# A change to a kernel

A Trainium2 kernel in raw Bass. Each change is traced through the code before it is run; then its result is given, and at the end why.

## The inputs

From the reference program:

~~~python
kernel_name = 'mk_adj_resnorm_d4_adj_64_d46c98'
~~~

The reference program's inputs, by name, type and shape:

~~~text
x: float32 [3327, 64]
adj: float32 [3327, 3327]
L0_gnn_W: float32 [64, 128]
L1_gnn_weight: float32 [64, 64]
L1_gnn_bias: float32 [64]
L2_gnn_W: float32 [128, 64]
L2_gnn_b: float32 [64]
L3_gnn_weight: float32 [64, 64]
L3_gnn_bias: float32 [64]
~~~

## The kernel

This version passes the check below. Parts that the changes do not touch are left out, as marked.

~~~python
import concourse.bass as bass
from concourse import mybir
from contextlib import ExitStack
import numpy as np
P = 128
N = 3327
NT = (N + P - 1) // P
NPAD = NT * P
C = 64
CA = C + 1
CW = 4
W = CW * P
CHUNKS = [(t, min(CW, NT - t)) for t in range(0, NT, CW)]
NC = len(CHUNKS)
NQ = NT // 2
SPLIT = 3
MAX_NEIGH = 100
LN_EPS = 1e-5
MIN_NORM = 1e-15
TANH_CLIP = 1.0 - 1e-05
LN_FLOOR = 1e-18
AB = W // CA
NB1 = (NT + AB - 1) // AB
OFF_ID, OFF_TRI, OFF_W0, OFF_W2 = 0, P, 2 * P, 2 * P + C
OFF_B1, OFF_B2, OFF_B3 = OFF_W2 + C, OFF_W2 + 2 * C, OFF_W2 + 3 * C
OFF_W1, OFF_W3 = OFF_B3 + C, OFF_B3 + 2 * C
NPAR = OFF_W3 + C
KG = C + 2
RING = 8
MR = 8
SR = 3
WR = 4
def adj_resnorm_program(nc, adjT, xin, params, out):
    f32, bf16 = mybir.dt.float32, mybir.dt.bfloat16
    u8, i16 = mybir.dt.uint8, mybir.dt.int16
    ALU, ACT, AX = mybir.AluOpType, mybir.ActivationFunctionType, mybir.AxisListType.X
    PAIRS = [(J, I, min(CW, NT - I)) for J in range(NT) for I in range(J, NT, CW)]
    NP_ = len(PAIRS)
    STAGE_FIRST = {J: min(k for k, p in enumerate(PAIRS) if p[0] == J) for J in range(NT)}
    STAGE_LAST = {J: max(k for k, p in enumerate(PAIRS) if p[0] == J) for J in range(NT)}
    LOADS = [("c", c, q) for c in range(NC) for q in range(NQ)]
    L1_BASE = len(LOADS)
    LOADS += [("p", k, 0) for k in range(NP_)]
    L2_BASE = len(LOADS)
    LOADS += [("c", c, q) for c in range(NC) for q in range(NQ)]
    def lower(k):
        return 1 if PAIRS[k][0] == PAIRS[k][1] else 0
# ... lines 48 to 51 left out
    HUSE = [("s", 0), ("s", 1)]
# ... lines 53 to 57 left out
    HB = {use: 6 + i % 2 for i, use in enumerate(HUSE)}
    ctx = ExitStack()
    with ctx:
        def sb(name, shape, dt=f32):
            return ctx.enter_context(nc.sbuf_tensor(name, shape, dt))
        def sem(name):
            return ctx.enter_context(nc.semaphore(name))
        def wait(eng, s, v):
            if v > 0:
                eng.wait_ge(s, v)
        par = sb("par", [P, NPAR])
        XA = sb("XA", [P, NT, CA])
        XB = sb("XB", [P, NT, CA])
        w8 = sb("w8", [P, NT, NPAD], u8)
        ring = sb("ring", [P, RING, 2 * W])
        gramM = sb("gramM", [KG, NPAD])
        gramF = sb("gramF", [P, NT, 2, KG])
        gramS = sb("gramS", [KG, SR, 2, P])
        scratch = sb("scratch", [P, 17, W])
        pb = sb("pb", [P, 2 * W + AB * P])
        tri = sb("tri", [P, P], bf16)
        neg = sb("neg", [P, P], bf16)
        s3 = (gramF[:, :, :, :].rearrange("p t a k -> p (t a k)")[:, 0:NT * SPLIT * C // 2].bitcast(bf16)
              .rearrange("p (t s c) -> p t s c", s=SPLIT, c=C))
        small = sb("small", [P, 16, NT])
        cst = sb("cst", [P, 4])
        PS = ctx.enter_context(nc.psum_tensor("PS", [P, 8, W], f32))
        ident = par[:, OFF_ID:OFF_ID + P]
        b_all = lambda off, nt: par[:, off:off + C].unsqueeze(1).to_broadcast([P, nt, C])
        deg, dcl, rdeg0, rdeg2, x2, Bv, coef, Bc, n2, nrm, mean, var, std, rstd, sdot, Av = (
# ... lines 88 to 95 left out
        ktb = [scratch[:, i, :] for i in (15, 16)]
        maskb = [scratch[:, i, :].bitcast(bf16).rearrange("p (j w) -> p j w", j=2) for i in range(3)]
        runb = [scratch[:, 3 + i // 2, (i % 2) * W // 2:(i % 2 + 1) * W // 2].bitcast(bf16) for i in range(MR)]
        WB = NT * P // 2
        wide = [scratch[:, :, :].rearrange("p a w -> p (a w)")[:, i * WB:(i + 1) * WB].bitcast(i16)
                .rearrange("p (j w) -> p j w", j=NT) for i in range(WR)]
        widebf = [scratch[:, :, :].rearrange("p a w -> p (a w)")[:, i * WB:(i + 1) * WB].bitcast(bf16)
                  .rearrange("p (j w) -> p j w", j=NT) for i in range(WR)]
        cat = pb[:, 0:W].rearrange("p (t c) -> p t c", c=2 * C)
        catT = pb[:, W:2 * W]
        yb = pb[:, 2 * W:2 * W + W // 2].rearrange("p (t c) -> p t c", c=C)
        sq = pb[:, 2 * W + W // 2:3 * W].rearrange("p (t c) -> p t c", c=C)
        rf = pb[:, 3 * W:3 * W + CW * KG].rearrange("p (t c) -> p t c", c=KG)
# ... lines 109 to 112 left out
        s_par, s_x, s_out = sem("s_par"), sem("s_x"), sem("s_out")
        s_ld = [sem(f"s_ld{i}") for i in range(RING)]
        s_cst = sem("s_cst")
        s_dve = sem("s_dve")
        s_mask, s_run, s_w8 = sem("s_mask"), sem("s_run"), sem("s_w8")
        S_ = {st: {n: sem(f"{n}{st}") for n in ("tile", "accread", "cat", "tp", "catT", "z", "var", "std", "new",
                                                 "xT", "xTc", "sup")} for st in (0, 2)}
        s_d2, s_D, s_relu, s_v, s_r, s_a, s_l, s_L, s_h, s_hT, s_kd, s_kt, s_agg = (
            sem("q_" + n) for n in ("d2", "D", "relu", "v", "r", "a", "l", "L", "h", "hT", "kd", "kt", "agg"))
        s_sT, s_sc, s_t, s_lv, s_go1 = sem("s_sT"), sem("s_sc"), sem("q_t"), sem("q_lv"), sem("s_go1")
# ... lines 123 to 125 left out
        block = ctx.enter_context(nc.Block())
        def bc(ap, nt, c=C):
            return ap.unsqueeze(2).to_broadcast([P, nt, c])
        slot = lambda n: ring[:, n % RING, :]
        WACT = [I for I in range(NT) if I % 3 == 2]
        WDVE = [I for I in range(NT) if I % 3 != 2]
        G3 = CHUNKS
        @block.sync
        def _(sp):
            sp.dma_start(par[:, :], params).then_inc(s_par, 16)
            sp.dma_start(XA[:, :, 0:C], xin).then_inc(s_x, 16)
            for n, (kind, k, q) in enumerate(LOADS):
                m = n - RING
                if m >= 0:
                    mk, mi, mq = LOADS[m]
                    if mk == "p":
                        wait(sp, s_kd, mi + 1)
                        wait(sp, s_kt, min(mi + 1, NP_ - 1))
                    elif m < L1_BASE:
                        wait(sp, s_mask, m + 1)
                        wait(sp, S_[0]["tile"], 2 * m + 2)
                    else:
                        wait(sp, S_[2]["tile"], 2 * (m - L2_BASE) + 2)
                if kind == "c":
                    I0, nt = CHUNKS[k]
                    J0 = NT - 2 - 2 * q
                    dst = slot(n).rearrange("p (j w) -> p j w", j=2)[:, :, 0:nt * P]
                    src = adjT[J0 * P:(J0 + 2) * P, I0 * P:(I0 + nt) * P].rearrange("(j p) w -> p j w", p=P)
                    sp.dma_start(dst, src).then_inc(s_ld[n % RING], 16)
                else:
                    J, I0, nt = PAIRS[k]
                    sp.dma_start(slot(n)[:, 0:nt * P],
                                 adjT[J * P:(J + 1) * P, I0 * P:(I0 + nt) * P]).then_inc(s_ld[n % RING], 16)
                    lo = lower(k)
                    if lo < nt:
                        dst = slot(n)[:, W + lo * P:W + nt * P].rearrange("p (b f) -> p b f", f=P)
                        src = adjT[(I0 + lo) * P:(I0 + nt) * P, J * P:(J + 1) * P].rearrange("(b p) f -> p b f", p=P)
                        sp.dma_start(dst, src).then_inc(s_ld[n % RING], 16)
            for g, (I0, nt) in enumerate(G3):
                wait(sp, s_o3, g + 1)
                sp.dma_start(out[:, I0:I0 + nt, :], XA[:, I0:I0 + nt, 0:C]).then_inc(s_out, 16)
            wait(sp, s_out, 16 * len(G3))
        def arrived(eng, n):
            wait(eng, s_ld[n % RING], ARRIVE[n])
        def tiles():
            for c in range(NC):
                for u in range(NT):
                    yield c * NT + u, c, u, NT - 1 - u
        @block.gpsimd
        def _(pool):
            nc.gpsimd.memset(neg[:, :], -1.0)
            nc.gpsimd.memset(cst[:, 0:1], LN_EPS)
            nc.gpsimd.memset(cst[:, 1:2], LN_FLOOR)
            nc.gpsimd.memset(cst[:, 2:3], -float(2 * P - MAX_NEIGH))
            nc.gpsimd.memset(XA[:, :, C:CA], 1.0).then_inc(s_cst, 1)
            for s in range(NP_ + 3):
                k = s - 1
                if 0 <= k < NP_:
                    w = PAIRS[k][2] * P
                    wait(pool, s_l, k + 1)
                    nc.gpsimd.tensor_tensor(lpb[k % 2][:, 0:w], lpb[k % 2][:, 0:w], lmb[k % 2][:, 0:w],
                                       ALU.subtract).then_inc(s_L, 1)
                k = s - 2
                if 0 <= k < NP_:
                    w = PAIRS[k][2] * P
                    wait(pool, s_h, k + 1)
                    arrived(pool, L1_BASE + k)
                    wait(pool, s_agg, k - 1)
                    nc.gpsimd.tensor_tensor(kdb[k % 2][:, 0:w], hb[k % 2][:, 0:w], slot(L1_BASE + k)[:, 0:w],
                                       ALU.mult).then_inc(s_kd, 1)
        @block.vector
        def _(dve):
            chain = [0]
            def link(ins):
                chain[0] += 1
                ins.then_inc(s_dve, 1)
                dve.wait_ge(s_dve, chain[0])
            v = nc.vector
            def norm_first(y, s, lo, hi, done):
                nt = hi - lo
                link(v.reduce_sum(mean[:, lo:hi], y, AX))
                link(v.tensor_scalar(mean[:, lo:hi], mean[:, lo:hi], 1.0 / C, None, ALU.mult))
                link(v.tensor_tensor(y, y, bc(mean[:, lo:hi], nt), ALU.subtract))
                link(v.tensor_tensor(s, y, y, ALU.mult))
                v.reduce_sum(var[:, lo:hi], s, AX).then_inc(done, 1)
            def norm_last(y, dst, lo, hi):
                link(v.reciprocal(rstd[:, lo:hi], std[:, lo:hi]))
                return v.tensor_tensor(dst, y, bc(rstd[:, lo:hi], hi - lo), ALU.mult)
            def post_a(st, c):
                I0, nt = CHUNKS[c]
                hi = I0 + nt
                q = S_[st]
                X = (XA if st == 0 else XA)[:, I0:hi, 0:C]
                wait(dve, q["tile"], (c + 1) * NT)
                if st == 0:
                    acc = PS[:, c % 2, 0:nt * CA].rearrange("p (t c) -> p t c", c=CA)
                    link(v.tensor_copy(deg[:, I0:hi].unsqueeze(2), acc[:, :, C:CA]))
                    link(v.tensor_scalar(rdeg0[:, I0:hi], deg[:, I0:hi], 1.0, None, ALU.add))
                    link(v.tensor_scalar(rdeg2[:, I0:hi], rdeg0[:, I0:hi], 1.0, None, ALU.max))
                    link(v.reciprocal(rdeg0[:, I0:hi], rdeg0[:, I0:hi]))
                    link(v.reciprocal(rdeg2[:, I0:hi], rdeg2[:, I0:hi]))
                    link(v.tensor_tensor(cat[:, 0:nt, C:2 * C], acc[:, :, 0:C], bc(rdeg0[:, I0:hi], nt), ALU.mult))
                else:
                    acc = PS[:, c % 2, 0:nt * C].rearrange("p (t c) -> p t c", c=C)
                    link(v.tensor_tensor(cat[:, 0:nt, C:2 * C], acc, X, ALU.add))
                    link(v.tensor_tensor(cat[:, 0:nt, C:2 * C], cat[:, 0:nt, C:2 * C], bc(rdeg2[:, I0:hi], nt), ALU.mult))
                v.tensor_copy(cat[:, 0:nt, 0:C], X).then_inc(q["cat"], 1)
            def post_b(st, c):
                I0, nt = CHUNKS[c]
                hi = I0 + nt
                q = S_[st]
                X = XA[:, I0:hi, 0:C]
                y, s = yb[:, 0:nt, :], sq[:, 0:nt, :]
                z = PS[:, 6, 0:nt * C].rearrange("p (t c) -> p t c", c=C)
                wait(dve, q["z"], c + 1)
                if st == 0:
                    link(v.tensor_tensor(y, z, X, ALU.add))
                else:
                    link(v.tensor_tensor(y, z, b_all(OFF_B2, nt), ALU.add))
                    link(v.tensor_scalar(y, y, 0.0, None, ALU.max))
                    link(v.tensor_tensor(s, y, y, ALU.mult))
                    v.reduce_sum(n2[:, I0:hi], s, AX).then_inc(s_n2, 1)
                    wait(dve, s_nrm, 1 + c + 1)
                    link(v.tensor_scalar(nrm[:, I0:hi], nrm[:, I0:hi], 1e-12, None, ALU.max))
                    link(v.reciprocal(nrm[:, I0:hi], nrm[:, I0:hi]))
                    link(v.tensor_tensor(y, y, bc(nrm[:, I0:hi], nt), ALU.mult))
                    link(v.tensor_tensor(y, y, X, ALU.add))
                norm_first(y, s, I0, hi, q["var"])
            def post_c(st, c):
# ... lines 255 to 258 left out
                new = XB[:, I0:hi, 0:C]
                wait(dve, q["std"], c + 1)
                if st == 2:
                    norm_last(y, new, I0, hi).then_inc(q["new"], 1)
                    return
                link(norm_last(y, new, I0, hi))
# ... lines 265 to 270 left out
                v.tensor_copy(rf[:, 0:nt, C:C + 1], x2c)
                v.memset(rf[:, 0:nt, C + 1:KG], 1.0).then_inc(q["new"], 1)
                for a in (0, 1):
                    v.tensor_scalar(gramF[:, I0:hi, a, 0:C], new, -2.0, None, ALU.mult)
# ... lines 275 to 277 left out
            def support(c):
                I0, nt = CHUNKS[c]
                wait(dve, S_[2]["sup"], c + 1)
                z = PS[:, 4, 0:nt * C].rearrange("p (t c) -> p t c", c=C)
                y, s = yb[:, 0:nt, :], sq[:, 0:nt, :]
                sc = float(2 ** (127 - MAX_NEIGH))
                link(v.tensor_scalar(y, z, sc, None, ALU.mult))
                link(v.tensor_copy(s3[:, I0:I0 + nt, 0, :], y))
                link(v.tensor_tensor(s, y, s3[:, I0:I0 + nt, 0, :], ALU.subtract))
                link(v.tensor_copy(s3[:, I0:I0 + nt, 1, :], s))
                v.tensor_tensor(s3[:, I0:I0 + nt, 2, :], s, s3[:, I0:I0 + nt, 1, :],
                                ALU.subtract).then_inc(s_x1, 1)
            wait(dve, s_par, 16)
            v.tensor_copy(tri[:, :], par[:, OFF_TRI:OFF_TRI + P]).then_inc(s_cst, 1)
            def hooks(st, c, q):
                if c < 0:
                    return
                if q == 1:
                    post_a(st, c)
                if q == 6:
                    post_b(st, c)
                if q == 7:
                    post_c(st, c)
                if q == 10 and st == 2:
                    support(c)
            def mask(g):
                c, q = divmod(g, NQ)
                w = CHUNKS[c][1] * P
                arrived(dve, g)
                wait(dve, S_[0]["tile"], 2 * (g - 3) + 2)
                v.tensor_scalar(maskb[g % 3][:, :, 0:w],
                                slot(g).rearrange("p (j w) -> p j w", j=2)[:, :, 0:w],
                                0.0, None, ALU.not_equal).then_inc(s_mask, 1)
            NG = NC * NQ
            mask(0)
            for g in range(NG):
                c, q = divmod(g, NQ)
                w = CHUNKS[c][1] * P
                if g + 1 < NG:
                    mask(g + 1)
                wait(dve, s_mask, g + 1)
                t = 2 * g
                m = maskb[g % 3]
# ... lines 321 to 323 left out
                else:
                    last = v.tensor_tensor(runb[(t + 2) % MR][:, 0:w], m[:, 1, 0:w], m[:, 0, 0:w], ALU.add)
                last.then_inc(s_run, 1)
                wait(dve, s_run, g + 1)
                hooks(0, c - 1, q)
            for q in range(NQ):
                hooks(0, NC - 1, q)
            link(v.tensor_scalar(dcl[:, :], deg[:, :], 1e-8, None, ALU.max))
# ... lines 332 to 334 left out
            link(v.tensor_tensor(coef[:, :], coef[:, :], dcl[:, :], ALU.mult))
            v.tensor_tensor(Bc[:, :], Bv[:, :], coef[:, :], ALU.mult).then_inc(s_go1, 1)
            for s in range(NP_ + 3):
                k = s - 1
                if 0 <= k < NP_:
                    w = PAIRS[k][2] * P
                    wait(dve, s_r, k + 1)
                    wait(dve, s_l, k - 1)
                    v.tensor_tensor(tb[k % 2][:, 0:w], d2b[k % 2][:, 0:w], rb[k % 3][:, 0:w], ALU.mult).then_inc(s_t, 1)
                    wait(dve, s_t, k + 1)
                    v.tensor_scalar(tb[k % 2][:, 0:w], tb[k % 2][:, 0:w], TANH_CLIP, None, ALU.min).then_inc(s_a, 1)
                k = s
                if k < NP_:
# ... lines 348 to 367 left out
            for b in range(NB1):
# ... lines 369 to 371 left out
                V, U = acc[:, :, 0:C], acc[:, :, C:CA]
                X = XB[:, lo:hi, 0:C]
# ... lines 374 to 389 left out
            Y = XA[:, :, 0:C]
# ... lines 391 to 402 left out
            def widen(I):
                wait(dve, s_l3, I - WR + 1)
                v.tensor_scalar(wide[I % WR], w8[:, :, I * P:(I + 1) * P], float(P), None,
                                ALU.mult).then_inc(s_wdv, 1)
# ... lines 407 to 413 left out
            for g, (I0, nt) in enumerate(G3):
# ... lines 415 to 428 left out
                wait(dve, s_sd3, g + 1)
                norm_last(y, XA[:, I0:hi, 0:C], I0, hi).then_inc(s_o3, 1)
        @block.scalar
        def _(act):
            a = nc.scalar
            def copy_catT(st, c):
                nt = CHUNKS[c][1]
                wait(act, S_[st]["tp"], c + 1)
                a.copy(catT[:, 0:nt * P], PS[:, 5, 0:nt * P]).then_inc(S_[st]["catT"], 1)
            def deviation(lo, hi, ready, n, done):
                wait(act, ready, n)
                a.activation(std[:, lo:hi], var[:, lo:hi], ACT.Sqrt, bias=cst[:, 0:1], scale=1.0 / C).then_inc(done, 1)
            def norm_std(st, c):
                I0, nt = CHUNKS[c]
                if st == 2:
                    wait(act, s_n2, 1 + c + 1)
                    a.activation(nrm[:, I0:I0 + nt], n2[:, I0:I0 + nt], ACT.Sqrt).then_inc(s_nrm, 1)
                deviation(I0, I0 + nt, S_[st]["var"], c + 1, S_[st]["std"])
            def copy_xT(st, c):
                I0, nt = CHUNKS[c]
                wait(act, S_[st]["xT"], c + 1)
                rows = KG if st == 0 else C
                a.copy(gramM[0:rows, I0 * P:(I0 + nt) * P], PS[0:rows, 7, 0:nt * P]).then_inc(S_[st]["xTc"], 1)
            def hooks(st, c, u):
                if c < 0:
                    return
                if u == 9:
                    copy_catT(st, c)
                if u == 14:
                    norm_std(st, c)
                if u == 20:
                    copy_xT(st, c)
            wait(act, s_cst, 2)
            for t, c, u, J in tiles():
                I0, nt = CHUNKS[c]
                wait(act, S_[0]["tile"], t + 1)
                a.activation(w8[:, J, I0 * P:(I0 + nt) * P], PS[:, 2 + t % 3, 0:nt * P], ACT.Relu,
                             bias=cst[:, 2:3]).then_inc(s_w8, 1)
                hooks(0, c - 1, u)
            for u in range(NT):
                hooks(0, NC - 1, u)
            def s_copy(J):
                wait(act, s_sT, J + 1)
                a.copy(gramS[:, J % SR, :, :].rearrange("k a p -> k (a p)"),
                       PS[0:KG, HB[("s", J)], 0:2 * P]).then_inc(s_sc, 1)
            s_copy(0)
            s_copy(1)
            for s in range(NP_ + 1):
                k = s
                if k < NP_:
                    w = PAIRS[k][2] * P
                    wait(act, s_d2, k + 1)
                    wait(act, s_a, k - 1)
                    a.activation(d2b[k % 2][:, 0:w], PS[:, 5, 0:w], ACT.Relu).then_inc(s_relu, 1)
                k = s - 1
                if 0 <= k:
                    w = PAIRS[k][2] * P
                    wait(act, s_a, k + 1)
                    wait(act, s_h, k - 1)
                    a.activation(lpb[k % 2][:, 0:w], tb[k % 2][:, 0:w], ACT.Ln, bias=1.0)
                    a.activation(lmb[k % 2][:, 0:w], tb[k % 2][:, 0:w], ACT.Ln, bias=1.0, scale=-1.0).then_inc(s_l, 1)
                k = s
                if k < NP_:
                    J = PAIRS[k][0]
                    w = PAIRS[k][2] * P
                    wait(act, s_v, k + 1)
                    a.activation(rb[k % 3][:, 0:w], rb[k % 3][:, 0:w], ACT.Ln, bias=cst[:, 1:2]).then_inc(s_lv, 1)
                    wait(act, s_lv, k + 1)
                    a.activation(rb[k % 3][:, 0:w], rb[k % 3][:, 0:w], ACT.Exp, scale=-0.5).then_inc(s_r, 1)
                    if STAGE_FIRST[J] == k and J + 2 < NT:
                        s_copy(J + 2)
            for b in range(NB1):
                lo, hi = b * AB, min(NT, b * AB + AB)
                nt = hi - lo
                for r in range(2):
                    i0, i1 = 4 * r, min(nt, 4 * r + 4)
                    wait(act, s_pT, 2 * b + r + 1)
                    a.copy(aggT[:, i0 * P:i1 * P], PS[0:C, b, 0:(i1 - i0) * P]).then_inc(s_pTc, 1)
            wait(act, s_n2, 1)
            a.activation(nrm[:, :], n2[:, :], ACT.Sqrt).then_inc(s_nrm, 1)
            wait(act, s_v1, 1)
            a.activation(sdot[:, :], nrm[:, :], ACT.Tanh).then_inc(s_th, 1)
            deviation(0, NT, s_v1, 2, s_sd1)
            def widen(I):
                wait(act, s_l3, I - WR + 1)
                a.activation(wide[I % WR], w8[:, :, I * P:(I + 1) * P], ACT.Copy, scale=float(P)).then_inc(s_wac, 1)
            wait(act, s_x1, 1)
            for I in WACT:
                if I < WR:
                    widen(I)
            for c in range(NC):
                for u in range(NT):
                    hooks(2, c, u)
            todo = [I for I in WACT if I >= WR]
            for g, (I0, nt) in enumerate(G3):
# ... lines 524 to 526 left out
        @block.tensor
        def _(pe):
            T = nc.tensor
            def transposes(st, c):
                nt = CHUNKS[c][1]
                wait(pe, S_[st]["cat"], c + 1)
                wait(pe, S_[st]["catT"], c)
                for i in range(nt):
                    last = T.transpose(PS[:, 5, i * P:(i + 1) * P], cat[:, i, :], ident)
                last.then_inc(S_[st]["tp"], 1)
            def project(st, c):
                nt = CHUNKS[c][1]
                wait(pe, S_[st]["catT"], c + 1)
                wait(pe, S_[st]["var"], c)
                off = OFF_W0 if st == 0 else OFF_W2
                for i in range(nt):
                    last = T.matmul(PS[:, 6, i * C:(i + 1) * C], catT[:, i * P:(i + 1) * P],
                                    par[:, off:off + C], start=True, stop=True)
                last.then_inc(S_[st]["z"], 1)
            def x_transposes(st, c):
                I0, nt = CHUNKS[c]
                wait(pe, S_[st]["new"], c + 1)
                wait(pe, S_[st]["xTc"], c)
                for i in range(nt):
                    src = rf[:, i, :] if st == 0 else XB[:, I0 + i, 0:C]
                    rows = KG if st == 0 else C
                    last = T.transpose(PS[0:rows, 7, i * P:(i + 1) * P], src, ident)
                last.then_inc(S_[st]["xT"], 1)
            def supports(c):
                I0, nt = CHUNKS[c]
                wait(pe, S_[2]["xTc"], c + 1)
                wait(pe, s_x1, 1 + c)
                for i in range(nt):
                    t = I0 + i
                    last = T.matmul(PS[:, 4, i * C:(i + 1) * C], gramM[0:C, t * P:(t + 1) * P],
                                    par[0:C, OFF_W3:OFF_W3 + C], start=True, stop=True)
                last.then_inc(S_[2]["sup"], 1)
            def hooks(st, c, u):
                if c < 0:
                    return
                if u == 7:
                    transposes(st, c)
                if u == 10:
                    project(st, c)
                if u == 17:
                    x_transposes(st, c)
                if u == 21 and st == 2:
                    supports(c)
            def stream(st, base):
                q = S_[st]
                ca = CA if st == 0 else C
                for t, c, u, J in tiles():
                    g, nt = t // 2, CHUNKS[c][1]
                    w = nt * P
                    jj = J % 2
                    arrived(pe, base + g)
                    if u == 0:
                        wait(pe, q["cat"], c - 1)
                    for i in range(nt):
                        last = T.matmul(PS[:, c % 2, i * ca:(i + 1) * ca],
                                        slot(base + g)[:, jj * W + i * P:jj * W + (i + 1) * P],
                                        XA[:, J, 0:ca], start=(u == 0 and i == 0), stop=(u == NT - 1),
                                        skip_group_check=True)
                    if st == 0:
                        bank = PS[:, 2 + t % 3, 0:w]
                        wait(pe, s_mask, g + 1)
                        wait(pe, s_w8, t - 2)
                        last = T.matmul(bank, tri[:, :], maskb[g % 3][:, jj, 0:w], start=True, stop=(u == 0))
                        if u == 1:
                            last = T.matmul(bank, neg[:, :], maskb[g % 3][:, 1, 0:w], start=False, stop=True)
                        elif u > 1:
                            wait(pe, s_run, g if u % 2 == 0 else g + 1)
                            last = T.matmul(bank, neg[:, :], runb[t % MR][:, 0:w], start=False, stop=True)
                    last.then_inc(q["tile"], 1)
                    hooks(st, c - 1, u)
                for u in range(NT):
                    hooks(st, NC - 1, u)
            wait(pe, s_par, 16)
            wait(pe, s_x, 16)
            wait(pe, s_cst, 2)
            stream(0, 0)
            def s_transposes(J):
                bank = HB[("s", J)]
                release(("s", J))
                wait(pe, s_sc, J - SR + 1)
                for v_ in (0, 1):
                    last = T.transpose(PS[0:KG, bank, v_ * P:(v_ + 1) * P], gramF[:, J, v_, :], ident)
                last.then_inc(s_sT, 1)
            def release(use):
                n = HUSE.index(use)
                if n >= 2:
                    kind, i = HUSE[n - 2]
                    wait(pe, s_sc if kind == "s" else s_kt, i + 1)
            def gram(k):
                J, I0, nt = PAIRS[k]
                w = nt * P
                if STAGE_FIRST[J] == k:
                    wait(pe, s_sc, J + 1)
                mv = gramM[:, I0 * P:I0 * P + w]
                wait(pe, s_relu, k)
                T.matmul(PS[:, 5, 0:w], gramS[:, J % SR, 1, :], mv, start=True, stop=True).then_inc(s_d2, 1)
                wait(pe, s_v, k)
                T.matmul(PS[:, 4, 0:w], gramS[:, J % SR, 0, :], mv, start=True, stop=True).then_inc(s_D, 1)
# ... lines 630 to 635 left out
            for s in range(NP_ + 3):
                if s < NP_:
                    J = PAIRS[s][0]
# ... lines 639 to 652 left out
                if 0 <= k < NP_:
# ... lines 654 to 656 left out
                    for i in range(nt):
                        I = I0 + i
# ... lines 659 to 683 left out
            stream(2, L2_BASE)
            wait(pe, s_x1, 1 + NC)
            for I in range(NT):
                if I in WACT:
# ... lines 688 to 696 left out
                                    s3[:, J, :, :].rearrange("p s c -> p (s c)"),
                                    start=(J == 0 and I % 2 == 0), stop=(J == NT - 1), skip_group_check=True)
                last.then_inc(s_l3, 1)
_INPUTS = ("adjT", "xin", "params")
def kernel(x, adj, L0_gnn_W, L1_gnn_weight, L1_gnn_bias, L2_gnn_W, L2_gnn_b, L3_gnn_weight, L3_gnn_bias):
    import concourse.bacc as bacc
    from concourse.bass_utils import run_bass_kernel_spmd
    pad = NPAD - N
    adjT = np.ascontiguousarray(np.pad(np.asarray(adj).T, ((0, pad), (0, pad))))
    xin = np.ascontiguousarray(np.pad(np.asarray(x), ((0, pad), (0, 0))).reshape(NT, P, C).transpose(1, 0, 2))
    tri = (2.0 * P * np.eye(P) - np.tril(np.ones((P, P)), -1)).astype(np.float32)
    rows = lambda b: np.broadcast_to(np.asarray(b), (P, C))
    tall = lambda w: np.pad(np.asarray(w), ((0, P - C), (0, 0)))
    params = np.ascontiguousarray(np.concatenate(
        [np.eye(P, dtype=np.float32), tri, np.asarray(L0_gnn_W).T, np.asarray(L2_gnn_W),
         rows(L1_gnn_bias), rows(L2_gnn_b), rows(L3_gnn_bias), tall(L1_gnn_weight), tall(L3_gnn_weight)], axis=1))
    arrays = {"adjT": adjT, "xin": xin, "params": params}
    nc = bacc.Bacc("TRN2", target_bir_lowering=False, num_devices=1)
    args = [nc.dram_tensor(n, arrays[n].shape, mybir.dt.float32, kind="ExternalInput").ap() for n in _INPUTS]
    out = nc.dram_tensor("out", (P, NT, C), mybir.dt.float32, kind="ExternalOutput").ap()
    adj_resnorm_program(nc, *args, out)
    r = run_bass_kernel_spmd(nc, [arrays], core_ids=[0])
    y = np.asarray(r.results[0]["out"])
    return np.ascontiguousarray(y.transpose(1, 0, 2).reshape(NPAD, C)[:N])
~~~

## The check

Each version is built for the chip and then run in the instruction-level simulator with its race detector on. The run must end, and the outputs must be finite and agree with the reference within bounds. A version can fail by a data race, a semaphore race, a deadlock, NaN or inf, wrong values, a read of memory that it has not written, or a refusal by the build. The simulator fills memory that was never written with NaN and refuses most reads of bytes that still belong to an earlier tile. The race detector takes semaphore waits and drains, with what follows from them, as order. Queue order serves between TensorE's matmuls and transposes, except in the row-tile case below; on another engine it does not order a compute instruction's write after an earlier compute instruction's read, whatever the distance. It also counts as data races, when nothing orders them, two engines on one PSUM bank and 32-partition quadrant, reads included; two matmuls from different row tiles of one tiling mode into one bank and quadrant; and two Pool instructions in which different Q7 cores both read or both write the same 16 partitions, the cores being counted from each operand's start partition. A wait on an engine's compute instruction covers its earlier compute instructions. Most reads of SBUF or PSUM bytes last written under another tensor's name are refused, padding included.

## Change 1, to the kernel above

~~~diff
--- before.py
+++ after.py
@@ -21,16 +21,16 @@
 LN_FLOOR = 1e-18
 AB = W // CA
 NB1 = (NT + AB - 1) // AB
-OFF_ID, OFF_TRI, OFF_W0, OFF_W2 = 0, P, 2 * P, 2 * P + C
-OFF_B1, OFF_B2, OFF_B3 = OFF_W2 + C, OFF_W2 + 2 * C, OFF_W2 + 3 * C
-OFF_W1, OFF_W3 = OFF_B3 + C, OFF_B3 + 2 * C
-NPAR = OFF_W3 + C
+OFF_ID, OFF_TRI = 0, P
+(OFF_W0X, OFF_W0N, OFF_W2X, OFF_W2N, OFF_B1, OFF_B2, OFF_B3, OFF_W1, OFF_W3,
+ NPAR) = (2 * P + i * C for i in range(10))
 KG = C + 2
+POOL_Q = 10
 RING = 8
 MR = 8
 SR = 3
 WR = 4
-def adj_resnorm_program(nc, adjT, xin, params, out):
+def adj_resnorm_program(nc, adjT, xin, xTin, params, out):
     f32, bf16 = mybir.dt.float32, mybir.dt.bfloat16
     u8, i16 = mybir.dt.uint8, mybir.dt.int16
     ALU, ACT, AX = mybir.AluOpType, mybir.ActivationFunctionType, mybir.AxisListType.X
@@ -81,6 +81,7 @@
               .rearrange("p (t s c) -> p t s c", s=SPLIT, c=C))
         small = sb("small", [P, 16, NT])
         cst = sb("cst", [P, 4])
+        one = cst[:, 3:4]
         PS = ctx.enter_context(nc.psum_tensor("PS", [P, 8, W], f32))
         ident = par[:, OFF_ID:OFF_ID + P]
         b_all = lambda off, nt: par[:, off:off + C].unsqueeze(1).to_broadcast([P, nt, C])
@@ -96,13 +97,14 @@
         ktb = [scratch[:, i, :] for i in (15, 16)]
         maskb = [scratch[:, i, :].bitcast(bf16).rearrange("p (j w) -> p j w", j=2) for i in range(3)]
         runb = [scratch[:, 3 + i // 2, (i % 2) * W // 2:(i % 2 + 1) * W // 2].bitcast(bf16) for i in range(MR)]
+        sum_pool = scratch[:, 7:9, :].rearrange("p a w -> p (a w)")
+        sum_dve = scratch[:, 9:11, :].rearrange("p a w -> p (a w)")
         WB = NT * P // 2
         wide = [scratch[:, :, :].rearrange("p a w -> p (a w)")[:, i * WB:(i + 1) * WB].bitcast(i16)
                 .rearrange("p (j w) -> p j w", j=NT) for i in range(WR)]
         widebf = [scratch[:, :, :].rearrange("p a w -> p (a w)")[:, i * WB:(i + 1) * WB].bitcast(bf16)
                   .rearrange("p (j w) -> p j w", j=NT) for i in range(WR)]
-        cat = pb[:, 0:W].rearrange("p (t c) -> p t c", c=2 * C)
-        catT = pb[:, W:2 * W]
+        accT = pb[:, 0:W]
         yb = pb[:, 2 * W:2 * W + W // 2].rearrange("p (t c) -> p t c", c=C)
         sq = pb[:, 2 * W + W // 2:3 * W].rearrange("p (t c) -> p t c", c=C)
         rf = pb[:, 3 * W:3 * W + CW * KG].rearrange("p (t c) -> p t c", c=KG)
@@ -114,9 +116,10 @@
         s_ld = [sem(f"s_ld{i}") for i in range(RING)]
         s_cst = sem("s_cst")
         s_dve = sem("s_dve")
-        s_mask, s_run, s_w8 = sem("s_mask"), sem("s_run"), sem("s_w8")
-        S_ = {st: {n: sem(f"{n}{st}") for n in ("tile", "accread", "cat", "tp", "catT", "z", "var", "std", "new",
-                                                 "xT", "xTc", "sup")} for st in (0, 2)}
+        s_mask, s_run, s_w8, s_cnt, s_sumd, s_sump, s_sum, s_xT2, s_xT2c = (
+            sem("s_" + n) for n in ("mask", "run", "w8", "cnt", "sumd", "sump", "sum", "xT2", "xT2c"))
+        S_ = {st: {n: sem(f"{n}{st}") for n in ("grp", "accT", "z", "var", "std", "new", "xT", "xTc",
+                                                 "sup")} for st in (0, 2)}
         s_d2, s_D, s_relu, s_v, s_r, s_a, s_l, s_L, s_h, s_hT, s_kd, s_kt, s_agg = (
             sem("q_" + n) for n in ("d2", "D", "relu", "v", "r", "a", "l", "L", "h", "hT", "kd", "kt", "agg"))
         s_sT, s_sc, s_t, s_lv, s_go1 = sem("s_sT"), sem("s_sc"), sem("q_t"), sem("q_lv"), sem("s_go1")
@@ -130,10 +133,16 @@
         WACT = [I for I in range(NT) if I % 3 == 2]
         WDVE = [I for I in range(NT) if I % 3 != 2]
         G3 = CHUNKS
+        def summed(g):
+            c, q = divmod(g, NQ)
+            if q < POOL_Q:
+                return s_sump, c * (POOL_Q - 1) + max(q, 1)
+            return s_sumd, c * (NQ - POOL_Q - 1) + max(q - POOL_Q, 1)
         @block.sync
         def _(sp):
             sp.dma_start(par[:, :], params).then_inc(s_par, 16)
             sp.dma_start(XA[:, :, 0:C], xin).then_inc(s_x, 16)
+            sp.dma_start(gramM[0:C, :], xTin).then_inc(s_x, 16)
             for n, (kind, k, q) in enumerate(LOADS):
                 m = n - RING
                 if m >= 0:
@@ -143,9 +152,10 @@
                         wait(sp, s_kt, min(mi + 1, NP_ - 1))
                     elif m < L1_BASE:
                         wait(sp, s_mask, m + 1)
-                        wait(sp, S_[0]["tile"], 2 * m + 2)
+                        wait(sp, S_[0]["grp"], m + 1)
+                        wait(sp, *summed(m))
                     else:
-                        wait(sp, S_[2]["tile"], 2 * (m - L2_BASE) + 2)
+                        wait(sp, S_[2]["grp"], m - L2_BASE + 1)
                 if kind == "c":
                     I0, nt = CHUNKS[k]
                     J0 = NT - 2 - 2 * q
@@ -177,7 +187,18 @@
             nc.gpsimd.memset(cst[:, 0:1], LN_EPS)
             nc.gpsimd.memset(cst[:, 1:2], LN_FLOOR)
             nc.gpsimd.memset(cst[:, 2:3], -float(2 * P - MAX_NEIGH))
-            nc.gpsimd.memset(XA[:, :, C:CA], 1.0).then_inc(s_cst, 1)
+            nc.gpsimd.memset(one, 1.0).then_inc(s_cst, 1)
+            for c in range(NC):
+                w = CHUNKS[c][1] * P
+                both = sum_pool[:, 0:2 * w]
+                load = lambda q: slot(c * NQ + q).rearrange("p (j w) -> p j w", j=2)[:, :, 0:w]
+                sums = both.rearrange("p (j w) -> p j w", j=2)
+                arrived(pool, c * NQ)
+                wait(pool, s_sum, c)
+                for q in range(1, POOL_Q):
+                    arrived(pool, c * NQ + q)
+                    nc.gpsimd.tensor_tensor(sums, load(0) if q == 1 else sums, load(q), ALU.add).then_inc(s_sump, 1)
+                    wait(pool, s_sump, c * (POOL_Q - 1) + q)
             for s in range(NP_ + 3):
                 k = s - 1
                 if 0 <= k < NP_:
@@ -211,37 +232,31 @@
             def norm_last(y, dst, lo, hi):
                 link(v.reciprocal(rstd[:, lo:hi], std[:, lo:hi]))
                 return v.tensor_tensor(dst, y, bc(rstd[:, lo:hi], hi - lo), ALU.mult)
-            def post_a(st, c):
+            def column_sums(c):
+                w = 2 * CHUNKS[c][1] * P
+                wait(dve, s_sump, (c + 1) * (POOL_Q - 1))
+                v.tensor_tensor(sum_dve[:, 0:w], sum_dve[:, 0:w], sum_pool[:, 0:w], ALU.add).then_inc(s_sum, 1)
+            def post_b(st, c):
                 I0, nt = CHUNKS[c]
                 hi = I0 + nt
                 q = S_[st]
-                X = (XA if st == 0 else XA)[:, I0:hi, 0:C]
-                wait(dve, q["tile"], (c + 1) * NT)
+                X = XA[:, I0:hi, 0:C]
+                y, s = yb[:, 0:nt, :], sq[:, 0:nt, :]
+                z = PS[:, 6, 0:nt * 2 * C].rearrange("p (t a c) -> p t a c", a=2, c=C)
+                wait(dve, q["z"], c + 1)
                 if st == 0:
-                    acc = PS[:, c % 2, 0:nt * CA].rearrange("p (t c) -> p t c", c=CA)
-                    link(v.tensor_copy(deg[:, I0:hi].unsqueeze(2), acc[:, :, C:CA]))
+                    link(v.tensor_copy(deg[:, I0:hi], PS[:, 5, 0:nt]))
                     link(v.tensor_scalar(rdeg0[:, I0:hi], deg[:, I0:hi], 1.0, None, ALU.add))
                     link(v.tensor_scalar(rdeg2[:, I0:hi], rdeg0[:, I0:hi], 1.0, None, ALU.max))
                     link(v.reciprocal(rdeg0[:, I0:hi], rdeg0[:, I0:hi]))
                     link(v.reciprocal(rdeg2[:, I0:hi], rdeg2[:, I0:hi]))
-                    link(v.tensor_tensor(cat[:, 0:nt, C:2 * C], acc[:, :, 0:C], bc(rdeg0[:, I0:hi], nt), ALU.mult))
+                    link(v.tensor_tensor(y, z[:, :, 0, :], bc(rdeg0[:, I0:hi], nt), ALU.mult))
+                    link(v.tensor_tensor(y, z[:, :, 1, :], y, ALU.add))
+                    link(v.tensor_tensor(y, y, X, ALU.add))
                 else:
-                    acc = PS[:, c % 2, 0:nt * C].rearrange("p (t c) -> p t c", c=C)
-                    link(v.tensor_tensor(cat[:, 0:nt, C:2 * C], acc, X, ALU.add))
-                    link(v.tensor_tensor(cat[:, 0:nt, C:2 * C], cat[:, 0:nt, C:2 * C], bc(rdeg2[:, I0:hi], nt), ALU.mult))
-                v.tensor_copy(cat[:, 0:nt, 0:C], X).then_inc(q["cat"], 1)
-            def post_b(st, c):
-                I0, nt = CHUNKS[c]
-                hi = I0 + nt
-                q = S_[st]
-                X = XA[:, I0:hi, 0:C]
-                y, s = yb[:, 0:nt, :], sq[:, 0:nt, :]
-                z = PS[:, 6, 0:nt * C].rearrange("p (t c) -> p t c", c=C)
-                wait(dve, q["z"], c + 1)
-                if st == 0:
-                    link(v.tensor_tensor(y, z, X, ALU.add))
-                else:
-                    link(v.tensor_tensor(y, z, b_all(OFF_B2, nt), ALU.add))
+                    link(v.tensor_tensor(y, z[:, :, 0, :], bc(rdeg2[:, I0:hi], nt), ALU.mult))
+                    link(v.tensor_tensor(y, z[:, :, 1, :], y, ALU.add))
+                    link(v.tensor_tensor(y, y, b_all(OFF_B2, nt), ALU.add))
                     link(v.tensor_scalar(y, y, 0.0, None, ALU.max))
                     link(v.tensor_tensor(s, y, y, ALU.mult))
                     v.reduce_sum(n2[:, I0:hi], s, AX).then_inc(s_n2, 1)
@@ -292,8 +307,8 @@
             def hooks(st, c, q):
                 if c < 0:
                     return
-                if q == 1:
-                    post_a(st, c)
+                if q == 0 and st == 0:
+                    column_sums(c)
                 if q == 6:
                     post_b(st, c)
                 if q == 7:
@@ -304,7 +319,7 @@
                 c, q = divmod(g, NQ)
                 w = CHUNKS[c][1] * P
                 arrived(dve, g)
-                wait(dve, S_[0]["tile"], 2 * (g - 3) + 2)
+                wait(dve, s_cnt, 2 * (g - 3) + 2)
                 v.tensor_scalar(maskb[g % 3][:, :, 0:w],
                                 slot(g).rearrange("p (j w) -> p j w", j=2)[:, :, 0:w],
                                 0.0, None, ALU.not_equal).then_inc(s_mask, 1)
@@ -325,6 +340,14 @@
                     last = v.tensor_tensor(runb[(t + 2) % MR][:, 0:w], m[:, 1, 0:w], m[:, 0, 0:w], ALU.add)
                 last.then_inc(s_run, 1)
                 wait(dve, s_run, g + 1)
+                if q > POOL_Q:
+                    sums = sum_dve[:, 0:2 * w].rearrange("p (j w) -> p j w", j=2)
+                    load = lambda q: slot(c * NQ + q).rearrange("p (j w) -> p j w", j=2)[:, :, 0:w]
+                    if q == POOL_Q + 1:
+                        wait(dve, S_[0]["z"], c)
+                    v.tensor_tensor(sums, load(POOL_Q) if q == POOL_Q + 1 else sums, load(q),
+                                    ALU.add).then_inc(s_sumd, 1)
+                    wait(dve, *summed(g))
                 hooks(0, c - 1, q)
             for q in range(NQ):
                 hooks(0, NC - 1, q)
@@ -431,10 +454,11 @@
         @block.scalar
         def _(act):
             a = nc.scalar
-            def copy_catT(st, c):
+            def copy_accT(st, c):
                 nt = CHUNKS[c][1]
-                wait(act, S_[st]["tp"], c + 1)
-                a.copy(catT[:, 0:nt * P], PS[:, 5, 0:nt * P]).then_inc(S_[st]["catT"], 1)
+                wait(act, S_[st]["grp"], (c + 1) * NQ)
+                wait(act, S_[st]["z"], c)
+                a.copy(accT[:, 0:nt * P], PS[:, c % 2, 0:nt * P]).then_inc(S_[st]["accT"], 1)
             def deviation(lo, hi, ready, n, done):
                 wait(act, ready, n)
                 a.activation(std[:, lo:hi], var[:, lo:hi], ACT.Sqrt, bias=cst[:, 0:1], scale=1.0 / C).then_inc(done, 1)
@@ -452,8 +476,8 @@
             def hooks(st, c, u):
                 if c < 0:
                     return
-                if u == 9:
-                    copy_catT(st, c)
+                if u == 3:
+                    copy_accT(st, c)
                 if u == 14:
                     norm_std(st, c)
                 if u == 20:
@@ -461,7 +485,7 @@
             wait(act, s_cst, 2)
             for t, c, u, J in tiles():
                 I0, nt = CHUNKS[c]
-                wait(act, S_[0]["tile"], t + 1)
+                wait(act, s_cnt, t + 1)
                 a.activation(w8[:, J, I0 * P:(I0 + nt) * P], PS[:, 2 + t % 3, 0:nt * P], ACT.Relu,
                              bias=cst[:, 2:3]).then_inc(s_w8, 1)
                 hooks(0, c - 1, u)
@@ -471,6 +495,7 @@
                 wait(act, s_sT, J + 1)
                 a.copy(gramS[:, J % SR, :, :].rearrange("k a p -> k (a p)"),
                        PS[0:KG, HB[("s", J)], 0:2 * P]).then_inc(s_sc, 1)
+            a.preload_act_table_set("natural_log_exp_and_others")
             s_copy(0)
             s_copy(1)
             for s in range(NP_ + 1):
@@ -517,6 +542,10 @@
                 if I < WR:
                     widen(I)
             for c in range(NC):
+                I0, nt = CHUNKS[c]
+                wait(act, s_xT2, c + 1)
+                a.copy(gramM[0:C, I0 * P:(I0 + nt) * P], PS[0:C, 7, 0:nt * P]).then_inc(s_xT2c, 1)
+            for c in range(NC):
                 for u in range(NT):
                     hooks(2, c, u)
             todo = [I for I in WACT if I >= WR]
@@ -527,21 +556,27 @@
         @block.tensor
         def _(pe):
             T = nc.tensor
-            def transposes(st, c):
-                nt = CHUNKS[c][1]
-                wait(pe, S_[st]["cat"], c + 1)
-                wait(pe, S_[st]["catT"], c)
+            def project(st, c):
+                I0, nt = CHUNKS[c]
+                WX, WN = (OFF_W0X, OFF_W0N) if st == 0 else (OFF_W2X, OFF_W2N)
+                wait(pe, S_[st]["accT"], c + 1)
+                wait(pe, S_[st]["var"], c)
                 for i in range(nt):
-                    last = T.transpose(PS[:, 5, i * P:(i + 1) * P], cat[:, i, :], ident)
-                last.then_inc(S_[st]["tp"], 1)
-            def project(st, c):
-                nt = CHUNKS[c][1]
-                wait(pe, S_[st]["catT"], c + 1)
-                wait(pe, S_[st]["var"], c)
-                off = OFF_W0 if st == 0 else OFF_W2
-                for i in range(nt):
-                    last = T.matmul(PS[:, 6, i * C:(i + 1) * C], catT[:, i * P:(i + 1) * P],
-                                    par[:, off:off + C], start=True, stop=True)
+                    o = i * 2 * C
+                    cols = slice((I0 + i) * P, (I0 + i + 1) * P)
+                    T.matmul(PS[:, 6, o:o + C], accT[:, i * P:(i + 1) * P], par[:, WN:WN + C],
+                             start=True, stop=(st == 0))
+                    if st == 2:
+                        T.matmul(PS[:, 6, o:o + C], gramM[0:C, cols], par[0:C, WN:WN + C], start=False, stop=True)
+                    last = T.matmul(PS[:, 6, o + C:o + 2 * C], gramM[0:C, cols], par[0:C, WX:WX + C],
+                                    start=True, stop=True)
+                if st == 0:
+                    wait(pe, s_sum, c + 1)
+                    w = nt * P
+                    for i in range(nt):
+                        T.matmul(PS[:, 5, i:i + 1], sum_dve[:, i * P:(i + 1) * P], one, start=True, stop=False)
+                        last = T.matmul(PS[:, 5, i:i + 1], sum_dve[:, w + i * P:w + (i + 1) * P], one,
+                                        start=False, stop=True)
                 last.then_inc(S_[st]["z"], 1)
             def x_transposes(st, c):
                 I0, nt = CHUNKS[c]
@@ -561,33 +596,31 @@
                     last = T.matmul(PS[:, 4, i * C:(i + 1) * C], gramM[0:C, t * P:(t + 1) * P],
                                     par[0:C, OFF_W3:OFF_W3 + C], start=True, stop=True)
                 last.then_inc(S_[2]["sup"], 1)
-            def hooks(st, c, u):
+            def hooks(st, c, q):
                 if c < 0:
                     return
-                if u == 7:
-                    transposes(st, c)
-                if u == 10:
+                if q == 3:
                     project(st, c)
-                if u == 17:
+                if q == 9:
                     x_transposes(st, c)
-                if u == 21 and st == 2:
+                if q == 11 and st == 2:
                     supports(c)
             def stream(st, base):
-                q = S_[st]
-                ca = CA if st == 0 else C
-                for t, c, u, J in tiles():
-                    g, nt = t // 2, CHUNKS[c][1]
-                    w = nt * P
-                    jj = J % 2
+                sems = S_[st]
+                for g in range(NC * NQ):
+                    c, q = divmod(g, NQ)
+                    w = CHUNKS[c][1] * P
+                    J0 = NT - 2 - 2 * q
                     arrived(pe, base + g)
-                    if u == 0:
-                        wait(pe, q["cat"], c - 1)
-                    for i in range(nt):
-                        last = T.matmul(PS[:, c % 2, i * ca:(i + 1) * ca],
-                                        slot(base + g)[:, jj * W + i * P:jj * W + (i + 1) * P],
-                                        XA[:, J, 0:ca], start=(u == 0 and i == 0), stop=(u == NT - 1),
+                    if q == 0:
+                        wait(pe, sems["accT"], c - 1)
+                    for half, jj in ((0, 1), (1, 0)):
+                        last = T.matmul(PS[half * C:(half + 1) * C, c % 2, 0:w], XA[:, J0 + jj, 0:C],
+                                        slot(base + g)[:, jj * W:jj * W + w], start=(q == 0), stop=(q == NQ - 1),
                                         skip_group_check=True)
-                    if st == 0:
+                    last.then_inc(sems["grp"], 1)
+                    for u in (2 * q, 2 * q + 1) if st == 0 else ():
+                        t, jj = c * NT + u, 1 - u % 2
                         bank = PS[:, 2 + t % 3, 0:w]
                         wait(pe, s_mask, g + 1)
                         wait(pe, s_w8, t - 2)
@@ -597,12 +630,20 @@
                         elif u > 1:
                             wait(pe, s_run, g if u % 2 == 0 else g + 1)
                             last = T.matmul(bank, neg[:, :], runb[t % MR][:, 0:w], start=False, stop=True)
-                    last.then_inc(q["tile"], 1)
-                    hooks(st, c - 1, u)
-                for u in range(NT):
-                    hooks(st, NC - 1, u)
+                        last.then_inc(s_cnt, 1)
+                    if st == 2 and q % 2 == 1 and g // 2 < NC:
+                        own_transposes(g // 2)
+                    hooks(st, c - 1, q)
+                for q in range(NQ):
+                    hooks(st, NC - 1, q)
+            def own_transposes(c):
+                I0, nt = CHUNKS[c]
+                wait(pe, s_xT2c, c)
+                for i in range(nt):
+                    last = T.transpose(PS[0:C, 7, i * P:(i + 1) * P], XA[:, I0 + i, 0:C], ident)
+                last.then_inc(s_xT2, 1)
             wait(pe, s_par, 16)
-            wait(pe, s_x, 16)
+            wait(pe, s_x, 32)
             wait(pe, s_cst, 2)
             stream(0, 0)
             def s_transposes(J):
@@ -697,7 +738,7 @@
                                     s3[:, J, :, :].rearrange("p s c -> p (s c)"),
                                     start=(J == 0 and I % 2 == 0), stop=(J == NT - 1), skip_group_check=True)
                 last.then_inc(s_l3, 1)
-_INPUTS = ("adjT", "xin", "params")
+_INPUTS = ("adjT", "xin", "xT", "params")
 def kernel(x, adj, L0_gnn_W, L1_gnn_weight, L1_gnn_bias, L2_gnn_W, L2_gnn_b, L3_gnn_weight, L3_gnn_bias):
     import concourse.bacc as bacc
     from concourse.bass_utils import run_bass_kernel_spmd
@@ -707,10 +748,13 @@
     tri = (2.0 * P * np.eye(P) - np.tril(np.ones((P, P)), -1)).astype(np.float32)
     rows = lambda b: np.broadcast_to(np.asarray(b), (P, C))
     tall = lambda w: np.pad(np.asarray(w), ((0, P - C), (0, 0)))
+    twice = lambda w: np.concatenate([w, w])
+    W0, W2 = np.asarray(L0_gnn_W).T, np.asarray(L2_gnn_W)
     params = np.ascontiguousarray(np.concatenate(
-        [np.eye(P, dtype=np.float32), tri, np.asarray(L0_gnn_W).T, np.asarray(L2_gnn_W),
+        [np.eye(P, dtype=np.float32), tri, tall(W0[:C]), twice(W0[C:]), tall(W2[:C]), twice(W2[C:]),
          rows(L1_gnn_bias), rows(L2_gnn_b), rows(L3_gnn_bias), tall(L1_gnn_weight), tall(L3_gnn_weight)], axis=1))
-    arrays = {"adjT": adjT, "xin": xin, "params": params}
+    xT = np.ascontiguousarray(np.pad(np.asarray(x), ((0, pad), (0, 0))).T)
+    arrays = {"adjT": adjT, "xin": xin, "xT": xT, "params": params}
     nc = bacc.Bacc("TRN2", target_bir_lowering=False, num_devices=1)
     args = [nc.dram_tensor(n, arrays[n].shape, mybir.dt.float32, kind="ExternalInput").ap() for n in _INPUTS]
     out = nc.dram_tensor("out", (P, NT, C), mybir.dt.float32, kind="ExternalOutput").ap()
~~~

### Trace

**Step 1. Hunks in order.**
- Constants: `params` becomes ten 64-column pieces (W0X, W0N, W2X, W2N, three biases, W1, W3); `POOL_Q = 10`; new argument `xTin`.
- `one = cst[:, 3:4]`; `sum_pool` is scratch rows 7–8 and `sum_dve` rows 9–10; `cat`/`catT` give way to `accT = pb[:, 0:W]`.
- Semaphores: `tile`, `accread`, `cat`, `tp`, `catT` go; `grp`, `accT`, `s_cnt`, `s_sumd`, `s_sump`, `s_sum`, `s_xT2`, `s_xT2c` come.
- Sync: a third initial DMA into `gramM[0:C, :]`; slot reuse waits on `grp` and `summed(m)`.
- Pool: memset of `one` replaces the XA ones column; column sums of loads 0–9 of each chunk.
- DVE: `post_a` removed; `column_sums` added, `post_b` rewritten, sums of loads 10–12 added.
- ACT: `copy_accT`, a table preload, and a loop of seven possible `gramM` copies waiting on `s_xT2`.
- PE: `project` rewritten (banks 6 and 5), `stream` per group with two 64-column halves, `own_transposes` into bank 7.
- Host: new params layout, `xT` input.

**Step 2. Sizes.** N = 3327 gives NT = (3327+127)//128 = 26, so NPAD = 3328 and NQ = 13. `CHUNKS` starts at 0, 4, 8, 12, 16, 20, 24, so NC = 7, with the last chunk of 2 tiles. Groups g run 0..90. Param offsets are 256 + 64i for i = 0..9; NPAR = 832, and the host concatenates 128+128+9·64 = 832. These agree.

**Step 3. Ring reuse and the sums.** Do the new waits close a cycle in stage 0? Load 8 needs m = 0: `s_mask` ≥ 1, `grp` ≥ 1, `s_sump` ≥ 1. Pool's q = 1 op needs loads 0 and 1 only, so it runs. Load 18 needs m = 10: `s_sumd` ≥ max(0,1) = 1, which DVE makes at q = 11 from loads 10 and 11. Load 20 needs m = 12: `s_sumd` ≥ 2, from g = 12. For c = 1, m = 13 asks `s_sump` ≥ 9 + 1 = 10, Pool's first op of chunk 1, which needs `s_sum` ≥ 1. `column_sums(0)` runs at DVE g = 13, having asked `s_sump` ≥ 9. That wait is already satisfiable from chunk 0, so nothing is circular here.

**Step 4. sum_dve against PE.** At q = 11 of chunk c, DVE does `wait(dve, S_[0]["z"], c)`, so chunk c−1's count matmuls, which precede the z increment, are done. `project(0, c)` sits in the PE hook at q = 3 of chunk c+1 and waits `s_sum` ≥ c+1, issued by DVE at q = 0. `copy_accT` sits at ACT u = 3 and needs `s_cnt` of u = 3, made at PE q = 1. DVE's `post_b` at q = 6 waits for z. Its masks up to that place need at most `s_cnt` of group q = 4, which PE issues after the q = 3 hook. Ordered, and able to advance.

**Step 5. PSUM in stage 0.** Each stream group writes partitions 0–63 and 64–127 of bank c % 2. The Trainium skill keeps `has_written` per bank and quadrant, so the two starts at q = 0 clear different quadrants. These are different column tiles with the same 128 rows; no row-tile conflict. Reuse of the bank at chunk c waits `accT` ≥ c−1, that is, the copy of chunk c−2. Bank 6 groups are opened and finished one after another, as are the count columns in bank 5. Both are read by DVE after z, and rewritten after `var`, which follows the reads in `post_b`. The z operand and the count columns give each DVE instruction only one PSUM tensor.

**Step 6. gramM in stage 0.** PE waits `s_x` ≥ 32, both DMAs complete. `copy_xT(0, c)` overwrites columns of chunk c after `xT` ≥ c+1, and PE's transposes at q = 9 come after `project` at q = 3. The old contents are read before they are replaced. `one` is written by Pool before its `s_cst` increment, and PE waits for 2 increments. Closed.

**Step 7. The layer-2 transposes: producer count.** ACT does:

`for c in range(NC): ... wait(act, s_xT2, c + 1)`

so it asks for 1, 2, …, 7. The only increment is `last.then_inc(s_xT2, 1)` in `own_transposes`, called only from

`if st == 2 and q % 2 == 1 and g // 2 < NC: own_transposes(g // 2)`.

Here q = g mod 13, not g. Are all seven chunks reached?
- g = 1, q = 1: chunk 0.
- g = 3: chunk 1. g = 5: chunk 2. g = 7: chunk 3. g = 9: chunk 4.
- g = 11, q = 11: chunk 5.
- g = 12, q = 12: even, skipped.
- g = 13, c = 1, q = 0: even, skipped.
- g = 14, q = 1: g // 2 = 7, not below NC.
- All later g have g // 2 ≥ 7.

Chunk 6 would need g = 12 or 13, and both have even q. `own_transposes(6)` is never issued, and `s_xT2` stops at 6. Since NQ is odd, parity flips at the chunk boundary exactly where the seventh call was due.

**Step 8. What that blocks.** ACT's copies for c = 0..5 pass; its seventh trip waits for `s_xT2` ≥ 7 for ever. It never reaches `hooks(2, ...)`, so `copy_accT(2, 0)` does not run and `accT` of stage 2 stays 0. PE goes on to g = 16 (c = 1, q = 3), where `hooks(2, 0, 3)` calls `project(2, 0)`: `wait(pe, S_[2]["accT"], 1)`. PE stops. DVE stops in `post_b(2, 0)` on `wait(dve, q["z"], 1)`. Sync then waits on `grp` for later loads. Could the left-out lines provide the seventh increment? `s_xT2` is a name introduced by the change, and every line the change adds is printed, so no.

**Step 9. Remaining places.** In stage 2, `own_transposes(c)` waits `s_xT2c` ≥ c before reusing bank 7, and chunk c's copy precedes it. `project(2, c)` would see gramM through `accT`, which follows all the copies on ACT. The wait that orders XA after layer 1 is in left-out lines and is not judged. The Trainium skill does not state the rules of `preload_act_table_set`; the left-out part of `post_c` is not judged either.

**Step 10. Weighing.** The stage 0 accesses traced are ordered, with no earlier fault among the printed lines. The missing seventh transpose is independent of timing: on every schedule ACT waits for 7 with only 6 increments in existence, and PE, DVE and Sync queue up behind it. The run is expected to stop in layer 2 without ending.

Verdict before the run: it deadlocks (chance of passing: 2 in 100).

### Result

The version deadlocked.

~~~text
DeadlockException: Deadlock detected!
simulate(): machine quiescent with 57 timeline(s) still parked — deadlock:
  core 0 I-10115: parked on SemWait { wait: SyncWait { sync_type: semaphore, id: 132, ant_name: Some("accT2"), wait_mode: sem_ge_imm, wait_value: Some(1), wait_reg: None }, receive_overhead_ns: 29 }
  core 0 I-11233: parked on SemWait { wait: SyncWait { sync_type: semaphore, id: 96, ant_name: Some("barrier_Pool_Activation_PE_DVE_SP_gather"), wait_mode: sem_ge_imm, wait_value: Some(4), wait_reg: None }, receive_overhead_ns: 8 }
  core 0 I-4569: parked on SemWait { wait: SyncWait { sync_type: semaphore, id: 133, ant_name: Some("z2"), wait_mode: sem_ge_imm, wait_value: Some(1), wait_reg: None }, receive_overhead_ns: 7 }
[cut]
~~~

## Trying a fix

Steps 7 and 8 found it. `accT2` at value 1 is PE's wait in `project(2, 0)`, and `z2` at 1 is DVE's in `post_b(2, 0)`. The message is cut before any `s_xT2` wait. The repair must make odd g, not odd q, select the call.

~~~diff
--- before.py
+++ after.py
@@ -632,5 +632,5 @@
                             last = T.matmul(bank, neg[:, :], runb[t % MR][:, 0:w], start=False, stop=True)
                         last.then_inc(s_cnt, 1)
-                    if st == 2 and q % 2 == 1 and g // 2 < NC:
+                    if st == 2 and g % 2 == 1 and g // 2 < NC:
                         own_transposes(g // 2)
                     hooks(st, c - 1, q)
~~~

Odd g from 1 to 13 now issues `own_transposes` for chunks 0 to 6, so `s_xT2` reaches 7. The last call, at g = 13, precedes `project(2, 0)` at g = 16, and its wait for `s_xT2c` at 6 needs only earlier copies. The remaining risk is what the deadlock hid: layer 2's bank 6 sums, the `gramM` overwrites, and left-out DVE lines that nothing has yet exercised. The printed orders hold, so a pass is likely. Chance of passing: 87 in 100.

The patched version passed the check.

The pass confirms that the count was the fault; the patched version was not run on a chip. The patch cures it, gives up nothing, and no other printed place needs mending. "The repair must make odd g" is too strong: calling `own_transposes(g)` for g below NC also supplies all seven calls. "left-out DVE lines that nothing has yet exercised" is false: the unchanged kernel passed with those lines.

## Why change 1 failed

The rule that decides the case comes from the code: a wait needs as many increments as it asks for. Before the change no such loop existed: the printed layer-2 hooks on PE and ACT sat at fixed u below NT, so each came once per chunk, whatever the parity of NQ.

A chip would hang too, though not run: the Trainium skill's page on debugging hangs lists unsatisfiable semaphore waits as a cause.

The trace in hindsight. Step 7 decided it, by counting the calls across the chunk boundary, and step 8 followed the block to the waits of stage 2.

Step 1 is false where it says "`params` becomes ten 64-column pieces": there are nine, and the tenth value is `NPAR`. Step 2 uses the right count, 9·64.

Step 9 is false where it says of `own_transposes(c)` that "chunk c's copy precedes it": `wait(pe, s_xT2c, c)` asks for the copies of chunks 0..c−1, and chunk c's own copy follows the transposes through `s_xT2`. The order on bank 7 holds all the same.

Step 9 left the table preload and the left-out lines open. The patched version keeps both, and its pass settles them for the check only. The trace named no second fault, and the run showed none.

To carry over. When a producer is placed by a condition on an index taken modulo a loop length, list every trip that passes, across the wrap as well, and compare the total with the highest value the consumer waits for; an odd length such as 13 flips the parity at each wrap.
